# A change to a kernel

A Trainium2 kernel in raw Bass. Each change is traced through the code before it is run; then its result is given, and at the end why.

## The inputs

The reference program's inputs, by name, type and shape:

~~~text
x: float32 [8, 256, 256]
ctx_1024: float32 [8, 256, 256]
L0_xattn_Wq: float32 [256, 256]
L0_xattn_bq: float32 [256]
L0_xattn_Wk: float32 [256, 256]
L0_xattn_bk: float32 [256]
L0_xattn_Wv: float32 [256, 256]
L0_xattn_bv: float32 [256]
L0_xattn_Wo: float32 [256, 256]
L0_xattn_bo: float32 [256]
L0_ffn_router_w1: float32 [256, 128]
L0_ffn_router_w2: float32 [128, 16]
L0_ffn_w1: float32 [16, 256, 512]
L0_ffn_w2: float32 [16, 256, 512]
L0_ffn_w3: float32 [16, 512, 256]
L1_xattn_Wq: float32 [1024, 256]
L1_xattn_bq: float32 [1024]
L1_xattn_Wk: float32 [1024, 256]
L1_xattn_bk: float32 [1024]
L1_xattn_Wv: float32 [1024, 256]
L1_xattn_bv: float32 [1024]
L1_xattn_Wo: float32 [256, 1024]
L1_ffn_router_w: float32 [8, 256]
L1_ffn_w1: float32 [256, 3072]
L1_ffn_w2: float32 [3072, 256]
L2_ffn_ln_gamma: float32 [256]
L2_ffn_ln_beta: float32 [256]
L2_ffn_fc1_q: int32 [256, 1024]
L2_ffn_fc1_scales: float32 [2, 1024]
L2_ffn_fc1_bias: float32 [1024]
L2_ffn_fc2_q: int32 [1024, 256]
L2_ffn_fc2_scales: float32 [8, 256]
L2_ffn_fc2_bias: float32 [256]
L3_xattn_in_proj_weight: float32 [768, 256]
L3_xattn_in_proj_bias: float32 [768]
L3_xattn_out_proj_weight: float32 [256, 256]
L3_xattn_out_proj_bias: float32 [256]
L3_ffn_weight: float32 [256, 256]
L3_ffn_bias: float32 [256]
~~~

## The kernel

This version passes the check below. Parts that the changes do not touch are left out, as marked.

~~~python
from contextlib import ExitStack
import concourse.bass as bass
from concourse import mybir
P = 128
F32 = mybir.dt.float32
F32R = mybir.dt.float32r
I32 = mybir.dt.int32
U32 = mybir.dt.uint32
ALU = mybir.AluOpType
ACT = mybir.ActivationFunctionType
AX = mybir.AxisListType
B, S, D = 8, 256, 256
TILES = B * S // P
KC = D // P
TB = S // P
EPS = 1e-5
BANK = 512
def first(n):
    return isinstance(n, int) and n == 0
# ... lines 20 to 24 left out
def norm_stats(nc, dve, src, sem, buf, tile0, n, count, at=0):
    for j in range(n):
        last = nc.vector.bn_stats(buf.stats[:, at + j, :], src[:, tile0 + j, :])
    last.then_inc(sem["stats"], 1)
    dve.wait_ge(sem["stats"], count + 1)
    nc.vector.memset(buf.veps[:, at:at + n], EPS)
    for j in range(n):
        last = nc.vector.bn_aggr(buf.mv[:, at + j, :], buf.stats[:, at + j, :])
    last.then_inc(sem["aggr"], 1)
    dve.wait_ge(sem["aggr"], count + 1)
    nc.vector.tensor_tensor(buf.veps[:, at:at + n], buf.veps[:, at:at + n], buf.mv[:, at:at + n, 1], ALU.add).then_inc(sem["veps"], 1)
def norm_rstd(nc, pool, chip, sem, buf, n, count, at=0):
    pool.wait_ge(sem["veps"], count + 1)
    nc.gpsimd.tensor_tensor(buf.rstd[:, at:at + n], buf.veps[:, at:at + n], chip.minus_half[:, 0:n], ALU.pow).then_inc(sem["rstd"], 1)
def norm_apply(nc, dve, src, sem, buf, tile0, n, count, out, sem_out, at=0):
    dve.wait_ge(sem["rstd"], count + 1)
    for j in range(n):
        last = nc.vector.tensor_scalar(out[:, j, :], src[:, tile0 + j, :], buf.mv[:, at + j, 0:1], buf.rstd[:, at + j:at + j + 1],
                                       ALU.subtract, ALU.mult)
    last.then_inc(sem_out, 1)
def early_norms(nc):
    at = -(-nc.sbuf_base // 32) * 32
# ... lines 47 to 70 left out
    norm_apply(nc, dve, chip.x, sem, chip.early, g * GT, GT, g, chip.early.hn[:, g * GT:(g + 1) * GT, :], sem["hn"], g * GT)
def stage_semaphores(nc, chip, stage, names):
    sems = {name: nc.alloc_semaphore(name=f"{stage}_{name}") for name in names.split()}
    chip.sems.this_stage += sems.values()
    return sems
# ... lines 76 to 85 left out
def norm_buffers(nc, ctx, stage, n):
    buf = Bufs()
    buf.stats = ctx.enter_context(nc.sbuf_tensor(f"{stage}_stats", [P, n, 6], F32))
    buf.mv = ctx.enter_context(nc.sbuf_tensor(f"{stage}_mv", [P, n, 2], F32))
    buf.veps = ctx.enter_context(nc.sbuf_tensor(f"{stage}_veps", [P, n], F32))
    buf.rstd = ctx.enter_context(nc.sbuf_tensor(f"{stage}_rstd", [P, n], F32))
    return buf
def head_attention(nc, chip, stage, w, prefetch):
    H, HD = 16, 64
    SCALE = HD ** -0.5
    E = H * HD
    NCH = E // P
# ... lines 98 to 100 left out
    NPROB = 4
    NPB = 2
    LAG = 3
    CPR = BANK // S
    NKQ = NCH // CPR
    NV = TB * E // BANK
# ... lines 107 to 114 stand in the diff
    PER = [len(rounds[k::NPB]) for k in range(NPB)]
    def unit(u):
        c, qt = divmod(u, TB)
        return c, (2 * c, 2 * c + 1), qt
    def rows(h):
        return (slice(0, HD), slice(HD, P)) if h % 2 == 0 else (slice(HD, P), slice(0, HD))
# ... lines 121 to 127 stand in the diff
    with ExitStack() as ctx:
        def sb(name, shape, dt=F32):
            return ctx.enter_context(nc.sbuf_tensor(f"{stage}_{name}", shape, dt))
        def pb(name, shape):
            return ctx.enter_context(nc.psum_tensor(f"{stage}_{name}", shape, F32))
        nb = norm_buffers(nc, ctx, stage, TB)
        hn = sb("hn", [P, TB, D])
        hT_hi, hT_lo = sb("hT_hi", [P, KC, S], F32R), sb("hT_lo", [P, KC, S], F32R)
        ctxT = sb("ctxT", [P, KC, S])
        ctx_hi, ctx_lo = sb("ctx_hi", [P, KC, S], F32R), sb("ctx_lo", [P, KC, S], F32R)
        fresh = {what: [sb(f"{what}_fresh_{n}", [P, CPR, S], F32R) for n in ("hi", "lo")] for what in "kq"}
        k_hi = sb("k_hi", [P, H, S], F32R)
        k_lo = sb("k_lo", [P, H, S], F32R)
        q2 = sb("q2", [P, H, S], F32R)
        vb = sb("vb", [P, TB, E])
        prob = sb("prob", [P, NPROB, 2, S])
        probT = sb("probT", [P, 2, KC, 2, S])
        oT_hi = sb("oT_hi", [P, NCH, TB, P], F32R)
        oT_lo_late = sb("oT_lo", [P, NCH - w.oT_early, TB, P], F32R)
        nmax = sb("nmax", [P, NPROB, 2])
        rsum = sb("rsum", [P, NPROB, 2])
        rinv = sb("rinv", [P, NPROB, 2])
        ps_score = [pb(f"score{i}", [P, 2, S]) for i in range(NB)]
        ps_T = [pb(f"T{i}", [P, KC, 2, P]) for i in range(2)]
        ps_o = [pb(f"o{i}", [P, S]) for i in range(2)]
        ps_p = [pb(f"proj{i}", [P, BANK]) for i in range(NPB)]
        sem = stage_semaphores(nc, chip, stage,
                   "stats aggr veps rstd hn zeros proj0 proj1 out ctx ctx_hi ctx_lo hT_hi hT_lo k_hi k_lo "
                   "q_hi q_lo vb score nmax prob rinv probn T probT pv oT oT_lo Wo_hi Wo_lo xadd wload x x_rest "
                   "k_placed0 k_placed1 k_placed2 k_placed3 q_placed0 q_placed1 q_placed2 q_placed3 e_stats e_aggr e_veps e_rstd e_hn")
# ... lines 158 to 165 stand in the diff
        def consumed(f, name):
            if name == "hT":
                return sem["hT_lo"], f + 1
            what, i = name
            if what == "v":
                return sem["vb"], f * NV + i + 1
            return sem[what + "_lo"], f * NCH + (i + 1) * CPR
# ... lines 173 to 176 left out
        def _(sp):
            def context(f):
                if not first(f):
                    sp.wait_ge(sem["ctx_lo"], f)
                for kc in range(KC):
                    sp.dma_start(ctxT[:, kc, :], chip.ctxT_dram[kc * P:(kc + 1) * P, bass.ds(f * S, S)]).then_inc(sem["ctx"], 16)
            context(0)
            for s in range(chip.x_early, GROUPS):
# ... lines 185 to 198 stand in the diff
                    for name, f in rounds_at(s, b, more, delay=1):
                        if name != "hT" and name[0] != "v":
                            place(f, *name)
                    if s == LAG + 2 and part is not None:
# ... lines 203 to 211 stand in the diff
                places(b, True, b - 1 if b - 1 < prefetch.early_parts else None)
            n += prefetch.early_parts
            places(B - 1, False)
            sp.wait_ge(sem["vb"], B * NV)
            n += prefetch.behind(sp, sem["wload"])
            sp.wait_ge(sem["wload"], 16 * n)
# ... lines 218 to 228 stand in the diff
                return ps_p[r % NPB]
            def front(f, name):
                if name == "hT":
                    pe.wait_ge(sem["hn"], f + 1)
                else:
                    if name == ("k", 0):
                        pe.wait_ge(sem["ctx_lo"], f + 1)
                    if name == ("q", 0):
                        pe.wait_ge(sem["hT_lo"], f + 1)
                    W, W_hi, W_lo = weights[name[0]]
                ps = claim(f, name)
# ... lines 240 to 244 left out
                elif name[0] == "v":
                    half, j = divmod(name[1], TB)
# ... lines 247 to 250 left out
                else:
                    hi, lo = (ctx_hi, ctx_lo) if name[0] == "k" else (hT_hi, hT_lo)
# ... lines 253 to 259 left out
            def scores(b, u):
# ... lines 261 to 264 left out
                after(pe, sem["prob"], b * NU + u + 1 - NB)
# ... lines 266 to 269 left out
                last.then_inc(sem["score"], 1)
            def transposes(b, u):
                pe.wait_ge(sem["probn"], b * NU + u + 1)
                after(pe, sem["probT"], b * NU + u - 1)
# ... lines 274 to 276 left out
                last.then_inc(sem["T"], 1)
            def weighted_values(b, c):
                if c % (NCH // 2) == 0:
                    pe.wait_ge(sem["vb"], b * NV + (1 if c == 0 else 2) * TB)
                pe.wait_ge(sem["probT"], b * NU + TB * (c + 1))
# ... lines 282 to 294 left out
                after(pe, sem["xadd"], b)
# ... lines 296 to 302 left out
            def batch(b, more):
                for s in range(NU):
                    scores(b, s)
                    if s >= LAG:
                        transposes(b, s - LAG)
                    elif not first(b):
                        transposes(b - 1, NU + s - LAG)
                    if s == OUT_STEP and not first(b):
# ... lines 311 to 313 left out
                    elif s <= LAG and (NU + s - LAG) % TB == 0 and not first(b):
                        weighted_values(b - 1, (NU + s - LAG) // TB - 1)
                    for name, f in rounds_at(s, b, more):
# ... lines 317 to 323 stand in the diff
            batch(B - 1, False)
            for u in range(NU - LAG, NU + 1):
                if u < NU:
# ... lines 327 to 331 left out
        def _(dve):
            def context_low(f):
                dve.wait_ge(sem["ctx_hi"], f + 1)
# ... lines 335 to 354 stand in the diff
                elif name[0] == "v":
                    place_v(f, name[1])
                else:
                    for c in range(name[1] * CPR, (name[1] + 1) * CPR):
                        low_part(name[0], f, c)
            def largest(b, u):
                dve.wait_ge(sem["score"], b * NU + u + 1)
                nc.vector.tensor_reduce(nmax[:, u % NPROB, :], ps_score[u % NB][:, :, :], AX.X, ALU.max, negate=True).then_inc(sem["nmax"], 1)
            def normalise(b, u):
                dve.wait_ge(sem["prob"], b * NU + u + 1)
                nc.vector.reciprocal(rinv[:, u % NPROB, :], rsum[:, u % NPROB, :]).then_inc(sem["rinv"], 1)
                dve.wait_ge(sem["rinv"], b * NU + u + 1)
                for i in range(2):
                    last = nc.vector.tensor_scalar(prob[:, u % NPROB, i, :], prob[:, u % NPROB, i, :], rinv[:, u % NPROB, i:i + 1], None, ALU.mult)
# ... lines 369 to 373 left out
            def add(b):
                dve.wait_ge(sem["out"], b + 1)
                xt = chip.x[:, bass.ds(b * TB, TB), :]
                nc.vector.tensor_tensor(xt, xt, ps_p[OUT][:, :].rearrange("p (j d) -> p j d", j=TB), ALU.add).then_inc(sem["xadd"], 1)
# ... lines 378 to 386 left out
                            dve.wait_ge(sem["vb"], B * NV)
                        early_stats(nc, dve, chip, e_sem, g)
            def batch(b, more):
                for s in range(NU):
# ... lines 391 to 401 left out
                    if more and s == 0:
                        if first(b):
                            for back in chip.x_back[1:]:
                                dve.wait_ge(back, 16)
                        norm_stats(nc, dve, chip.x, sem, nb, (b + 1) * TB, TB, b + 1)
                    if more and s == 2:
                        norm_apply(nc, dve, chip.x, sem, nb, (b + 1) * TB, TB, b + 1, hn, sem["hn"])
                    if s == OUT_STEP + 1 and not first(b):
                        add(b - 1)
                    if not more:
                        norms_ahead(s)
                    if more and s == CTX_STEP:
# ... lines 414 to 421 stand in the diff
            with dve.Fori(1, B - 1) as b:
                batch(b, True)
            batch(B - 1, False)
# ... lines 425 to 430 left out
        def _(act):
            def context_high(f):
                act.wait_ge(sem["ctx"], 16 * KC * (f + 1))
                if not first(f):
                    act.wait_ge(*projected(f - 1, ("v", NV - 1)))
# ... lines 436 to 452 stand in the diff
                elif name[0] in "kq":
                    for c in range(name[1] * CPR, (name[1] + 1) * CPR):
                        high_part(name[0], f, c)
            def exponentials(b, u):
                act.wait_ge(sem["nmax"], b * NU + u + 1)
                for i in range(2):
                    last = nc.scalar.activation(prob[:, u % NPROB, i, :], ps_score[u % NB][:, i, :], ACT.Exp,
                                                bias=nmax[:, u % NPROB, i:i + 1], accum_out=rsum[:, u % NPROB, i:i + 1])
                last.then_inc(sem["prob"], 1)
            def keep_probT(b, u):
                c, hh, qt = unit(u)
                act.wait_ge(sem["T"], b * NU + u + 1)
                if qt == 0:
                    after(act, sem["pv"], b * NCH + c - 1)
                nc.scalar.copy(probT[:, c % 2, :, :, qt * P:(qt + 1) * P], ps_T[u % 2][:, :, :, :]).then_inc(sem["probT"], 1)
            def keep_output(b, c):
                act.wait_ge(sem["pv"], b * NCH + c + 1)
                nc.scalar.activation(oT_hi[:, c, :, :], ps_o[c % 2][:, :].rearrange("p (q s) -> p q s", q=TB), ACT.Identity,
                                     bias=w.bv[:, c:c + 1]).then_inc(sem["oT"], 1)
            def batch(b, more):
                for s in range(NU):
                    for name, f in rounds_at(s, b, more, delay=1):
                        read_round(f, name)
                    if s >= LAG:
                        keep_probT(b, s - LAG)
                    elif not first(b):
                        keep_probT(b - 1, NU + s - LAG)
                    exponentials(b, s)
                    if s > LAG and (s - LAG) % TB == 0:
                        keep_output(b, (s - LAG) // TB - 1)
                    elif s <= LAG and (NU + s - LAG) % TB == 0 and not first(b):
# ... lines 484 to 497 stand in the diff
            batch(B - 1, False)
            for u in range(NU - LAG, NU + 1):
                if u < NU:
                    keep_probT(B - 1, u)
                if u % TB == 0:
                    keep_output(B - 1, u // TB - 1)
        @block.gpsimd
# ... lines 505 to 512 stand in the diff
                norm_rstd(nc, pool, chip, sem, nb, TB, f)
            for g in range(chip.early_groups):
                early_rstd(nc, pool, chip, e_sem, g)
def narrow_head_attention(nc, chip, stage, w, prefetch, late=(), x_rest=(), linear=None, out=None, start=()):
    H, HD = 16, 16
    SCALE = HD ** -0.5
    E = H * HD
    NCH = E // P
    NPAIR = H // 2
    NT = B * NPAIR
    PPU = 4
# ... lines 524 to 529 left out
    NPT = 4
    NO = 4
    NV = 3
    NPROJ = 3
    LAG = 7
    HALF = 64
    K1, K2 = 3 * HD, 3 * HD + 2
    STRIP = 2 * HD
# ... lines 538 to 545 left out
    BLOCK, TOP, TINY = 32, 7.5, 1e-30
# ... lines 547 to 569 left out
    with ExitStack() as ctx:
        def sb(name, shape, dt=F32):
            return ctx.enter_context(nc.sbuf_tensor(f"{stage}_{name}", shape, dt))
        def pb(name, shape):
            return ctx.enter_context(nc.psum_tensor(f"{stage}_{name}", shape, F32))
        nb = norm_buffers(nc, ctx, stage, TB)
        hn = sb("hn", [P, TB, D])
        hT_hi, hT_lo = sb("hT_hi", [P, KC, S], F32R), sb("hT_lo", [P, KC, S], F32R)
        ctxT = sb("ctxT", [P, KC, S])
# ... lines 579 to 581 left out
        k_hi, k_lo, q_hi, q_lo = (sb(n, [P, NCH, S], F32R) for n in ("k_hi", "k_lo", "q_hi", "q_lo"))
        qa, ka = (sb(n, [P, RING, PPU, S], F32R) for n in ("qa", "ka"))
        vb = sb("vb", [P, NV, TB, H, STRIP])
        row_of_ones = sb("row_of_ones", [K2 - K1, S], F32R)
        probT = sb("probT", [P, NPT, 2, KC, S])
# ... lines 587 to 589 left out
        nmax = sb("nmax", [P, 2, TB, 2 * PPU])
        m_hi, m_lo = (sb(n, [2 * PPU, 2, S], F32R) for n in ("m_hi", "m_lo"))
        rinv = sb("rinv", [P, 2, 2 * TB * PPU])
# ... lines 593 to 600 left out
        sem = stage_semaphores(nc, chip, stage,
                               "stats aggr veps rstd hn ones bq W_hi W_lo ctx ctx_hi ctx_lo xbias wload late x_next x_rest "
                               "row_of_ones ka_ones x_first ident k_raw q_raw v_raw consts hTp qp kp vp mTp OTp BTp outp hT_hi hT_lo q_hi q_lo k_hi k_lo vb m_hi m_lo rinv on oT xadd "
                               "score nmax st exp pv osb qrow0 qrow1 qrow2 qrow3 krow0 krow1 krow2 krow3 mrow0 mrow1"
                               + (" e_stats e_aggr e_veps e_rstd e_hn" if start else "")
                               + (" l_stats l_aggr l_veps l_rstd l_hn amax qscale iscale v grid unit low big t_ up upp step rows_ "
# ... lines 607 to 610 left out
        consumed = {"hT": "hT_lo", "q": "q_lo", "k": "k_lo", "v": "vb", "mT": "m_lo", "OT": "on", "BT": "oT", "out": "xadd", "XT": "kept", "lin": "l_xadd"}
        ROWS = 2 * 3 * 16
        def placed(kind, u):
            return sem[f"{kind}row{u % RING}"], ROWS * (u // RING + 1)
        def three(a_hi, a_lo, b_hi, b_lo):
            return [(a, b, kc) for a, b in ((a_hi, b_hi), (a_hi, b_lo), (a_lo, b_hi)) for kc in range(KC)]
        def bank(kind, n):
            return ps_proj[BANK_OF[kind, n]]
        block = ctx.enter_context(nc.Block())
        @block.sync
        def _(sp):
# ... lines 622 to 625 left out
            def place(kind, u, parts=(0, 1, 2)):
                f, c = divmod(u, UPB)
                hi, lo, to = (q_hi, q_lo, qa) if kind == "q" else (k_hi, k_lo, ka)
                sp.wait_ge(sem[kind + "_lo"], f + 1)
                for t, part in enumerate((hi, lo, hi) if kind == "q" else (hi, hi, lo)):
                    for i in range(2 if t in parts else 0):
                        row = i * HALF + t * HD
                        sp.dma_start(to[row:row + HD, u % RING, :, :].bitcast(F32),
                                     part[i * HALF:(i + 1) * HALF, c, :].bitcast(F32)).then_inc(placed(kind, u)[0], 16)
# ... lines 635 to 672 left out
                    pe.wait_ge(sem["hn"], n + 1)
# ... lines 674 to 681 left out
                        pe.wait_ge(sem["hT_lo"], n + 1)
# ... lines 683 to 693 left out
                    pe.wait_ge(sem["nmax"], 2 * PPU * (n + 1))
# ... lines 695 to 733 left out
                        pe.wait_ge(sem["nmax"], 2 * (T - 1) + i + 1)
# ... lines 735 to 752 left out
                    last_s.then_inc(sem["score"], 1)
# ... lines 754 to 758 left out
                    pe.wait_ge(sem["vb"], f + 1)
# ... lines 760 to 785 left out
                dve.wait_ge(sem["hT_hi"], f + 1)
                nc.vector.tensor_tensor(hT_lo[:, :, :], bank("hT", f)[:, :].rearrange("p (k s) -> p k s", k=KC),
                                        hT_hi[:, :, :].bitcast(F32), ALU.subtract).then_inc(sem["hT_lo"], 1)
            def low_part(kind, f):
                lo, hi, bias = (k_lo, k_hi, w.bk) if kind == "k" else (q_lo, q_hi, w.bq)
                dve.wait_ge(sem[kind + "_hi"], f + 1)
# ... lines 792 to 806 left out
                nc.vector.reciprocal(rinv[:, u % 2, :], heads[:, :, HD]).then_inc(sem["rinv"], 1)
                after(dve, sem["BTp"], u - 1)
                dve.wait_ge(sem["rinv"], u + 1)
                nc.vector.tensor_tensor(on[:, u % 2, :, :].rearrange("p q (h d) -> p (q h) d", d=HD), heads[:, :, 0:HD],
                                        rinv[:, u % 2, :].unsqueeze(2).to_broadcast([P, 2 * TB * PPU, HD]), ALU.mult).then_inc(sem["on"], 1)
            def largest(t, i):
                u, j = divmod(t, PPU)
                if i == 0 and j == 0:
                    after(dve, sem["mTp"], u - 1)
                dve.wait_ge(sem["score"], 2 * t + i + 1)
                nc.vector.tensor_reduce(nmax[:, u % 2, :, i * PPU + j], ps_s[i][:, :, :], AX.X, ALU.max, negate=True).then_inc(sem["nmax"], 1)
            def add(b):
                if w.bo is not None:
                    dve.wait_ge(sem["xbias"], b + 1)
                dve.wait_ge(sem["outp"], b + 1)
                xt = chip.x[:, b * TB:(b + 1) * TB, :]
                nc.vector.tensor_tensor(xt, xt, bank("out", b)[:, :].rearrange("p (j d) -> p j d", j=TB), ALU.add).then_inc(sem["xadd"], 1)
# ... lines 824 to 845 left out
                    dve.wait_ge(sem["xadd"], i)
# ... lines 847 to 852 left out
                        dve.wait_ge(sem["wload"], 32)
# ... lines 854 to 911 left out
                        after(dve, sem["hTp"], f)
                        norm_apply(nc, dve, chip.x, sem, nb, f * TB, TB, f, hn, sem["hn"])
# ... lines 914 to 942 left out
                act.wait_ge(sem["hTp"], f + 1)
                after(act, sem["qp"], f)
                nc.scalar.copy(hT_hi[:, :, :], bank("hT", f)[:, :].rearrange("p (k s) -> p k s", k=KC)).then_inc(sem["hT_hi"], 1)
# ... lines 946 to 955 left out
                last.then_inc(sem[kind + "_hi"], 1)
# ... lines 957 to 1009 left out
            def place_first_queries():
                act.wait_ge(sem["q_hi"], 1)
                for t in (0, 2):
                    for i in range(2):
                        row = i * HALF + t * HD
                        act.dma_start(qa[row:row + HD, 0, :, :].bitcast(F32),
                                      q_hi[i * HALF:(i + 1) * HALF, 0, :].bitcast(F32)).then_inc(placed("q", 0)[0], 16)
# ... lines 1017 to 1049 left out
                    loads = prefetch(act, sem["wload"])
            act.wait_ge(sem["wload"], 16 * loads)
# ... lines 1052 to 1063 left out
                    pool.wait_ge(sem["hn"], b + 1)
# ... lines 1065 to 1067 left out
            def context_low(f):
                pool.wait_ge(sem["ctx_hi"], f + 1)
                nc.gpsimd.tensor_tensor(ctx_lo[:, :, :], ctxT[:, :, :], ctx_hi[:, :, :].bitcast(F32), ALU.subtract).then_inc(sem["ctx_lo"], 1)
# ... lines 1071 to 1113 left out
def expert_choice_ffn(nc, chip, stage, w, prefetch, heads):
# ... lines 1115 to 1122 left out
    with ExitStack() as ctx:
# ... lines 1124 to 1127 left out
        sb("early", [P, chip.early.words])
        nb, hn = chip.early, chip.early.hn
        E_G = chip.early_groups
        hT = sb("hT", [P, KC, B * S])
        routerT = sb("routerT", [P, B * S])
        prob = sb("prob", [P, S])
        nmax = sb("nmax", [P, 1])
        rsum = sb("rsum", [P, 1])
        rinv = sb("rinv", [P, 1])
        best = sb("best", [P, CAP])
        place = sb("place", [P, CAP], U32)
# ... lines 1139 to 1145 left out
        rows = hn[:, 0:2 * SLOTS, :].rearrange("p (q s) d -> p q s d", q=2)
        z = hn[:, 2 * SLOTS:4 * SLOTS, :].rearrange("p (q s) d -> p q s d", q=2)
        rowsT_hi, rowsT_lo = (sb(f"rowsT_{n}", [P, KC, SN], F32R) for n in ("hi", "lo"))
# ... lines 1149 to 1159 left out
        sem = stage_semaphores(nc, chip, stage,
                   "stats aggr veps rstd hn hTp hT hidden routerT logit top next nmax exp slotp slot "
                   "saved heads_hi heads_lo rows_due gathered0 gathered1 rowsTp rowsT up gate y y_hi y_lo rowsT_lo W_hi W_lo down weighted added wload raw")
# ... lines 1163 to 1173 left out
                    sp.wait_ge(sem["hn"], g - E_G + 1)
# ... lines 1175 to 1178 left out
                sp.dma_start(w.raw, chip.experts_dram[bass.ds(e * P, P), :]).then_inc(sem["raw"], 16)
# ... lines 1180 to 1190 left out
            def transpose_h(g):
                if g >= E_G:
                    pe.wait_ge(sem["hn"], g - E_G + 1)
                for kc in range(KC):
                    after(pe, sem["hT"], (g - 1) * KC + kc + 1)
                    for j in range(GT):
                        last = nc.tensor.transpose(ps_T[kc][:, j * P:(j + 1) * P], hn[:, g * GT + j, kc * P:(kc + 1) * P], chip.ident[:, :])
                    last.then_inc(sem["hTp"], 1)
# ... lines 1199 to 1375 left out
        def _(act):
            def keep_hT(g):
                for kc in range(KC):
                    act.wait_ge(sem["hTp"], g * KC + kc + 1)
                    nc.scalar.copy(hT[:, kc, g * GN:(g + 1) * GN], ps_T[kc][:, :]).then_inc(sem["hT"], 1)
# ... lines 1381 to 1478 left out
def context_attention(nc, chip, stage, prefetch, w, q):
    with ExitStack() as ctx:
        def sb(name, shape, dt=F32):
            return ctx.enter_context(nc.sbuf_tensor(f"{stage}_{name}", shape, dt))
        def pb(name, shape):
            return ctx.enter_context(nc.psum_tensor(f"{stage}_{name}", shape, F32))
        nb = norm_buffers(nc, ctx, stage, TB)
        hn = sb("hn", [P, TB, D])
        hT = sb("hT", [P, KC, S])
        ctxT = sb("ctxT", [P, KC, B * S])
        ctxr = sb("ctxr", [P, TILES, D])
        prob = sb("prob", [P, TB, S])
        probT = sb("probT", [P, KC, TB, P])
        nmax = sb("nmax", [P, TB])
        rsum = sb("rsum", [P, TB])
        rinv = sb("rinv", [P, TB])
        ps_h = pb("h", [P, KC, S])
# ... lines 1496 to 1502 stand in the diff
            def context(f):
                after(sp, sem["ctxT"], 16 * KC * f)
                after(sp, sem["ctxr"], 16 * f)
                for kc in range(KC):
                    sp.dma_start(ctxT[:, kc, bass.ds(f * S, S)], chip.ctxT_dram[kc * P:(kc + 1) * P, bass.ds(f * S, S)]).then_inc(sem["ctxT"], 16)
                sp.dma_start(ctxr[:, bass.ds(f * TB, TB), :], chip.ctx_dram[bass.ds(f * S, S), :].rearrange("(t p) d -> p t d", p=P)).then_inc(sem["ctxr"], 16)
# ... lines 1509 to 1511 left out
            for f in range(B):
                context(f)
                if f == B - 4:
                    raw = prefetch.first(sp, sem["raw"])
            sp.wait_ge(sem["ctxT"], 16 * KC * B)
            sp.wait_ge(sem["ctxr"], 16 * B)
            rest = prefetch.rest(sp, sem["wload"])
            sp.wait_ge(sem["raw"], 16 * raw)
            sp.wait_ge(sem["wload"], 16 * rest)
        @block.tensor
        def _(pe):
            def transpose_h(f):
                pe.wait_ge(sem["hn"], f + 1)
                after(pe, sem["hT"], f)
                for j in range(TB):
                    for kc in range(KC):
                        last = nc.tensor.transpose(ps_h[:, kc, j * P:(j + 1) * P], hn[:, j, kc * P:(kc + 1) * P], chip.ident[:, :])
                last.then_inc(sem["hTp"], 1)
            def scores(f):
                pe.wait_ge(sem["ctxT"], 16 * KC * (f + 1))
                pe.wait_ge(sem["hT"], f + 1)
                after(pe, sem["prob"], f - 1)
# ... lines 1534 to 1537 left out
                last.then_inc(sem["score"], 1)
            def transpose_prob(b):
                pe.wait_ge(sem["prob"], b + 1)
                after(pe, sem["probT"], b)
                for qt in range(TB):
                    for kc in range(KC):
                        last = nc.tensor.transpose(ps_T[:, kc, qt, :], prob[:, qt, kc * P:(kc + 1) * P], chip.ident[:, :])
                last.then_inc(sem["T"], 1)
            def values(b):
                pe.wait_ge(sem["ctxr"], 16 * (b + 1))
                pe.wait_ge(sem["probT"], b + 1)
                after(pe, sem["xadd"], b)
                for qt in range(TB):
                    for kc in range(KC):
                        last = nc.tensor.matmul(ps_o[:, qt, :], probT[:, kc, qt, :], ctxr[:, b * TB + kc, :], start=(kc == 0), stop=(kc == KC - 1))
# ... lines 1553 to 1570 stand in the diff
                        xt = chip.x[:, t, :]
                        last = nc.vector.scalar_tensor_tensor(xt, chip.pair_out[:, i, t, :], chip.share[:, i, t:t + 1], xt, ALU.mult, ALU.add)
                    last.then_inc(sem["taken"], 1)
                    dve.wait_ge(sem["taken"], 2 * f + i + 1)
            def stats(f):
                norm_stats(nc, dve, chip.x, sem, nb, f * TB, TB, f)
            def norm(f):
                after(dve, sem["hTp"], f)
                norm_apply(nc, dve, chip.x, sem, nb, f * TB, TB, f, hn, sem["hn"])
            def largest(f):
                dve.wait_ge(sem["score"], f + 1)
                nc.vector.tensor_reduce(nmax[:, :], ps_s[f % 2][:, :, :], AX.X, ALU.max, negate=True).then_inc(sem["nmax"], 1)
            def invert(b):
                dve.wait_ge(sem["prob"], b + 1)
                after(dve, sem["xadd"], b)
                nc.vector.reciprocal(rinv[:, :], rsum[:, :]).then_inc(sem["rinv"], 1)
            def add(b):
                dve.wait_ge(sem["rinv"], b + 1)
                dve.wait_ge(sem["out"], b + 1)
                for j in range(TB):
                    xt = chip.x[:, b * TB + j, :]
                    last = nc.vector.scalar_tensor_tensor(xt, ps_o[:, j, :], rinv[:, j:j + 1], xt, ALU.mult, ALU.add)
                last.then_inc(sem["xadd"], 1)
            for f in range(2):
                take(f)
# ... lines 1596 to 1625 stand in the diff
                nc.scalar.mul(hT[:, :, :], ps_h[:, :, :], float(D) ** -0.5).then_inc(sem["hT"], 1)
            def keep_prob(b):
                act.wait_ge(sem["nmax"], b + 1)
                after(act, sem["T"], b)
                after(act, sem["rinv"], b)
                for qt in range(TB):
                    last = nc.scalar.activation(prob[:, qt, :], ps_s[b % 2][:, qt, :], ACT.Exp, bias=nmax[:, qt:qt + 1],
                                                accum_out=rsum[:, qt:qt + 1])
                last.then_inc(sem["prob"], 1)
            def keep_probT(b):
                act.wait_ge(sem["T"], b + 1)
                nc.scalar.copy(probT[:, :, :, :], ps_T[:, :, :, :]).then_inc(sem["probT"], 1)
            for k, done in enumerate(chip.scattered):
                act.wait_ge(done, chip.all_scattered[k])
# ... lines 1640 to 1650 stand in the diff
            q.high_weights(act, 0)
# ... lines 1652 to 1658 stand in the diff
                if f == 5:
                    norm_rstd(nc, pool, chip, q.sem, q.nb, GT, 0)
GT = 4
GN = GT * P
GROUPS = TILES // GT
def quantised_front(nc, chip, ctx, stage, w):
    q = Bufs()
    F = 1024
    NF = F // P
    def sb(name, shape, dt=F32):
        return ctx.enter_context(nc.sbuf_tensor(f"{stage}_{name}", shape, dt))
    def pb(name, shape):
        return ctx.enter_context(nc.psum_tensor(f"{stage}_{name}", shape, F32))
    def semaphores(stage, names):
        return {name: nc.alloc_semaphore(name=f"{stage}_{name}") for name in names.split()}
    q.na = norm_buffers(nc, ctx, stage + "a", GT)
    q.nb = norm_buffers(nc, ctx, stage + "b", GT)
# ... lines 1676 to 1686 left out
    def transpose_h(pe, g):
        pe.wait_ge(sem["hn"], g + 1)
        for kc in range(KC):
            after(pe, sem["hT"], g * KC + kc + 1 - KC)
            for j in range(GT):
                last = nc.tensor.transpose(q.ps_h[kc][:, j * P:(j + 1) * P], q.hn[:, j, kc * P:(kc + 1) * P], chip.ident[:, :])
            last.then_inc(sem["hTp"], 1)
    def dequantise(n):
        raw, scale = ((w.q1, w.s1), (w.q2, w.s2))[n]
        nc.vector.scalar_tensor_tensor(q.W[n][:, :, :], raw, -128.0, scale, ALU.add, ALU.mult).then_inc(sem["dequant"], 1)
# ... lines 1697 to 1699 left out
    def low_h(dve, g):
        for kc in range(KC):
            dve.wait_ge(sem["hT_hi"], g * KC + kc + 1)
            nc.vector.tensor_tensor(q.hT_lo[:, kc, :], q.hT[:, kc, :], q.hT_hi[:, kc, :].bitcast(F32), ALU.subtract).then_inc(sem["hT_lo"], 1)
# ... lines 1704 to 1714 left out
    def keep_hT(act, g):
        for kc in range(KC):
            act.wait_ge(sem["hTp"], g * KC + kc + 1)
            after(act, sem["up"], g * NF)
            nc.scalar.activation(q.hT[:, kc, :], q.ps_h[kc][:, :], ACT.Identity, bias=w.beta[:, kc:kc + 1],
                                 scale=w.gamma[:, kc:kc + 1]).then_inc(sem["hT"], 1)
        for kc in range(KC):
            act.wait_ge(sem["hT"], g * KC + kc + 1)
            nc.scalar.copy(q.hT_hi[:, kc, :], q.hT[:, kc, :]).then_inc(sem["hT_hi"], 1)
# ... lines 1724 to 1726 left out
def quantised_ffn(nc, chip, stage, w, prefetch, q):
    F = 1024
    NF = F // P
    with ExitStack() as ctx:
        def sb(name, shape, dt=F32):
            return ctx.enter_context(nc.sbuf_tensor(f"{stage}_{name}", shape, dt))
        def pb(name, shape):
            return ctx.enter_context(nc.psum_tensor(f"{stage}_{name}", shape, F32))
        na, h, hT_hi, hT_lo, sa, sem = q.na, q.h, q.hT_hi, q.hT_lo, q.sa, q.sem
# ... lines 1736 to 1790 left out
            def add(g):
                dve.wait_ge(sem["xres"], g + 1)
                for i in range(2):
                    dve.wait_ge(sem["down"], g * 2 + i + 1)
                    xt = chip.x[:, bass.ds(g * GT + 2 * i, 2), :]
                    nc.vector.scalar_tensor_tensor(xt, ps_z[i][:, :, :], 0.5, xt, ALU.mult, ALU.add).then_inc(sem["xadd"], 1)
# ... lines 1797 to 1946 left out
            def transpose_h(g):
                if g >= E_G:
                    pe.wait_ge(sem["hn"], g - E_G + 1)
                for kc in range(KC):
                    after(pe, sem["hT"], (g - 1) * KC + kc + 1)
                    for j in range(GT):
                        last = nc.tensor.transpose(ps_T[kc][:, j * P:(j + 1) * P], hn[:, g * GT + j, kc * P:(kc + 1) * P], chip.ident[:, :])
                    last.then_inc(sem["hTp"], 1)
# ... lines 1955 to 1973 left out
            def invert():
                for c in range(NP):
                    if c % (NP // EQ) == 0:
                        pe.wait_ge(sem["col"], c // (NP // EQ) + 1)
                    last = nc.tensor.matmul(ps_pair, col[:, c, :], tile_of[:, c, :, :], start=(c == 0), stop=(c == NP - 1))
                last.then_inc(sem["pair"], 1)
# ... lines 1980 to 2159 left out
            def keep_hT(g):
                after(act, sem["routed"], g - 1)
                for kc in range(KC if g < GROUPS - 1 else 1):
                    act.wait_ge(sem["hTp"], g * KC + kc + 1)
                    nc.scalar.copy(hT[:, g % 2, kc, :], ps_T[kc][:, :]).then_inc(sem["hT"], 1)
# ... lines 2165 to 2479 left out
~~~

## The check

Each version is built for the chip and then run in the instruction-level simulator with its race detector on. The run must end, and the outputs must be finite and agree with the reference within bounds. A version can fail by a data race, a semaphore race, a deadlock, NaN or inf, wrong values, a read of memory that it has not written, or a refusal by the build. The simulator fills memory that was never written with NaN and refuses most reads of bytes that still belong to an earlier tile. The race detector takes semaphore waits and drains, with what follows from them, as order. Queue order serves between TensorE's matmuls and transposes, except in the row-tile case below; on another engine it does not order a compute instruction's write after an earlier compute instruction's read, whatever the distance. It also counts as data races, when nothing orders them, two engines on one PSUM bank and 32-partition quadrant, reads included; two matmuls from different row tiles of one tiling mode into one bank and quadrant; and two Pool instructions in which different Q7 cores both read or both write the same 16 partitions, the cores being counted from each operand's start partition. A wait on an engine's compute instruction covers its earlier compute instructions. Most reads of SBUF or PSUM bytes last written under another tensor's name are refused, padding included.

## Change 1, to the kernel above

~~~diff
--- before.py
+++ after.py
@@ -107,8 +107,9 @@
     STEP = {"hT": 6, ("k", 0): 7, ("q", 0): 8, ("k", 1): 10, ("q", 1): 11, ("v", 0): 12, ("k", 2): 13, ("v", 1): 14, ("q", 2): 15,
             ("k", 3): NU + 1, ("q", 3): NU + 2, ("v", 2): NU + LAG, ("v", 3): NU + LAG + 1}
     rounds = list(STEP)
-    early = ["hT", ("k", 0), ("q", 0)]
-    FIRST_STEP = {("k", 1): 0, ("q", 1): 0, ("v", 0): 1, ("k", 2): 1, ("v", 1): 2, ("q", 2): 2, ("k", 3): 3, ("q", 3): 3, ("v", 2): 4, ("v", 3): 4}
+    early = [("k", 0), "hT", ("v", 0), ("q", 0), ("v", 1), ("k", 1)]
+    FIRST_STEP = {("q", 1): 0, ("k", 2): 1, ("q", 2): 2, ("k", 3): 3, ("q", 3): 3, ("v", 2): 4, ("v", 3): 4}
+    first_rounds = early + list(FIRST_STEP)
     OUT_STEP = LAG + 2
     CTX_STEP = LAG + 3
     OUT = len(rounds) % NPB
@@ -121,7 +122,7 @@
     COPIES = {"k": 6, "q": 4}
     def rounds_at(s, b, more, delay=0):
         if first(b):
-            own = [name for name in rounds if name in FIRST_STEP and FIRST_STEP[name] + delay == s]
+            own = [name for name in first_rounds if name in FIRST_STEP and FIRST_STEP[name] + delay == s]
         else:
             own = [name for name in rounds if STEP[name] + delay == NU + s]
         return [(name, b) for name in own] + [(name, b + 1) for name in rounds if more and STEP[name] + delay == s]
@@ -158,8 +159,12 @@
         e_sem = {name: sem["e_" + name] for name in "stats aggr veps rstd hn".split()}
         weights = {"k": (w.WkT, w.Wk_hi, w.Wk_lo), "q": (w.WqT, w.Wq_hi, w.Wq_lo), "v": (w.WvT, w.Wv_hi, w.Wv_lo)}
         proj = (sem["proj0"], sem["proj1"])
+        def order(f):
+            return first_rounds if first(f) else rounds
+        def bank(f, name):
+            return ps_p[order(f).index(name) % NPB]
         def projected(f, name):
-            r = rounds.index(name)
+            r = order(f).index(name)
             return proj[r % NPB], f * PER[r % NPB] + r // NPB + 1
         def placed(f, what, i):
             return sem[f"{what}_placed{i}"], 16 * COPIES[what] * (f + 1)
@@ -185,14 +190,14 @@
                 sp.wait_ge(chip.landed[s], 16)
                 sp.dma_start(chip.x[:, s * GT:(s + 1) * GT, :], chip.x_rows.rearrange("(t p) d -> p t d", p=P)[:, s * GT:(s + 1) * GT, :]).then_inc(chip.x_back[s], 16)
             context(1)
-            def place(f, what, i):
+            def place(f, what, i, parts=("hi", "lo")):
                 sp.wait_ge(sem[what + "_lo"], f * NCH + (i + 1) * CPR)
                 hi, lo = fresh[what]
                 for half in range(2):
                     own, other = rows(half)
                     heads = slice(2 * CPR * i + half, 2 * CPR * (i + 1), 2)
                     copies = [(k_hi, own, hi), (k_hi, other, hi), (k_lo, own, lo)] if what == "k" else [(q2, own, hi), (q2, other, lo)]
-                    for to, at, part in copies:
+                    for to, at, part in copies if len(parts) == 2 else copies[1:]:
                         sp.dma_start(to[at, heads, :].bitcast(F32), part[own, :, :].bitcast(F32)).then_inc(placed(f, what, i)[0], 16)
             def places(b, more, part=None):
                 for s in range(NU):
@@ -203,9 +208,9 @@
                         prefetch.part(sp, sem["wload"], part)
                     if s == CTX_STEP and b + 2 < B:
                         context(b + 2)
-            sp.wait_ge(sem["zeros"], 1)
-            for what in "kq":
-                place(0, what, 0)
+            place(0, "k", 0)
+            place(0, "q", 0, parts=("lo",))
+            place(0, "k", 1)
             places(0, True)
             n = prefetch.beside(sp, sem["wload"])
             for b in range(1, B - 1):
@@ -218,11 +223,11 @@
         @block.tensor
         def _(pe):
             def claim(f, name):
-                r = rounds.index(name)
+                r = order(f).index(name)
                 if r >= NPB:
-                    pe.wait_ge(*consumed(f, rounds[r - NPB]))
+                    pe.wait_ge(*consumed(f, order(f)[r - NPB]))
                 elif not first(f):
-                    last_of_bank = rounds[r::NPB][-1]
+                    last_of_bank = order(f - 1)[r::NPB][-1]
                     pe.wait_ge(*consumed(f - 1, last_of_bank))
                     if r == OUT:
                         after(pe, sem["xadd"], f - 1)
@@ -317,7 +322,7 @@
                         front(f, name)
             for name in early:
                 front(0, name)
-            pe.wait_ge(sem["zeros"], 1)
+            pe.wait_ge(sem["zeros"], 2)
             batch(0, True)
             with pe.Fori(1, B - 1) as b:
                 batch(b, True)
@@ -335,20 +340,20 @@
                 nc.vector.tensor_tensor(ctx_lo[:, :, :], ctxT[:, :, :], ctx_hi[:, :, :].bitcast(F32), ALU.subtract).then_inc(sem["ctx_lo"], 1)
             def hT_low(f):
                 dve.wait_ge(sem["hT_hi"], f + 1)
-                nc.vector.tensor_tensor(hT_lo[:, :, :], ps_p[0][:, :].rearrange("p (k s) -> p k s", k=KC), hT_hi[:, :, :].bitcast(F32),
+                nc.vector.tensor_tensor(hT_lo[:, :, :], bank(f, "hT")[:, :].rearrange("p (k s) -> p k s", k=KC), hT_hi[:, :, :].bitcast(F32),
                                         ALU.subtract).then_inc(sem["hT_lo"], 1)
             def low_part(what, f, c):
                 if c % CPR == 0:
                     dve.wait_ge(sem[what + "_hi"], f * NCH + c + CPR)
-                k, o = rounds.index((what, c // CPR)) % NPB, c % CPR
+                ps, o = bank(f, (what, c // CPR)), c % CPR
                 (hi, lo), bias = fresh[what], (w.bk if what == "k" else w.bq)
-                nc.vector.scalar_tensor_tensor(lo[:, o, :], ps_p[k][:, o * S:(o + 1) * S], bias[:, c:c + 1], hi[:, o, :].bitcast(F32),
+                nc.vector.scalar_tensor_tensor(lo[:, o, :], ps[:, o * S:(o + 1) * S], bias[:, c:c + 1], hi[:, o, :].bitcast(F32),
                                                ALU.add, ALU.subtract).then_inc(sem[what + "_lo"], 1)
             def place_v(f, i):
                 dve.wait_ge(*projected(f, ("v", i)))
-                k, (half, j) = rounds.index(("v", i)) % NPB, divmod(i, TB)
+                half, j = divmod(i, TB)
                 at = slice(half * BANK, (half + 1) * BANK)
-                nc.vector.tensor_copy(vb[:, j, at], ps_p[k][:, :]).then_inc(sem["vb"], 1)
+                nc.vector.tensor_copy(vb[:, j, at], bank(f, ("v", i))[:, :]).then_inc(sem["vb"], 1)
             def read_round(f, name):
                 if name == "hT":
                     hT_low(f)
@@ -414,8 +419,8 @@
                         context_low(b + 1)
             dve.wait_ge(chip.x_back[0], 16)
             norm_stats(nc, dve, chip.x, sem, nb, 0, TB, 0)
+            context_low(0)
             norm_apply(nc, dve, chip.x, sem, nb, 0, TB, 0, hn, sem["hn"])
-            context_low(0)
             for name in early:
                 read_round(0, name)
             batch(0, True)
@@ -436,17 +441,17 @@
                 nc.scalar.copy(ctx_hi[:, :, :], ctxT[:, :, :]).then_inc(sem["ctx_hi"], 1)
             def hT_high(f):
                 act.wait_ge(*projected(f, "hT"))
-                nc.scalar.copy(hT_hi[:, :, :], ps_p[0][:, :].rearrange("p (k s) -> p k s", k=KC)).then_inc(sem["hT_hi"], 1)
+                nc.scalar.copy(hT_hi[:, :, :], bank(f, "hT")[:, :].rearrange("p (k s) -> p k s", k=KC)).then_inc(sem["hT_hi"], 1)
             def high_part(what, f, c):
                 act.wait_ge(*projected(f, (what, c // CPR)))
-                k, o = rounds.index((what, c // CPR)) % NPB, c % CPR
+                ps, o = bank(f, (what, c // CPR)), c % CPR
                 if o == 0:
                     if c > 0:
                         act.wait_ge(*placed(f, what, c // CPR - 1))
                     elif not first(f):
                         act.wait_ge(*placed(f - 1, what, NKQ - 1))
                 hi, bias = fresh[what][0], (w.bk if what == "k" else w.bq)
-                nc.scalar.activation(hi[:, o, :], ps_p[k][:, o * S:(o + 1) * S], ACT.Identity, bias=bias[:, c:c + 1]).then_inc(sem[what + "_hi"], 1)
+                nc.scalar.activation(hi[:, o, :], ps[:, o * S:(o + 1) * S], ACT.Identity, bias=bias[:, c:c + 1]).then_inc(sem[what + "_hi"], 1)
             def read_round(f, name):
                 if name == "hT":
                     hT_high(f)
@@ -484,14 +489,25 @@
                         keep_output(b - 1, (NU + s - LAG) // TB - 1)
                     if more and s == CTX_STEP:
                         context_high(b + 1)
-            for h in range(2):
+            def zeros(h):
                 own, other = rows(h)
                 finite = chip.ident[other, :].unsqueeze(1).unsqueeze(1).to_broadcast([HD, NCH, KC, P])
-                last = nc.scalar.activation(k_lo[other, :, :].rearrange("p (c h) (a b) -> p c h a b", h=2, b=P)[:, :, h, :, :], finite, ACT.Copy, scale=0.0)
-            last.then_inc(sem["zeros"], 1)
+                nc.scalar.activation(k_lo[other, :, :].rearrange("p (c h) (a b) -> p c h a b", h=2, b=P)[:, :, h, :, :], finite, ACT.Copy,
+                                     scale=0.0).then_inc(sem["zeros"], 1)
+            def place_first_queries():
+                act.wait_ge(sem["q_hi"], CPR)
+                for half in range(2):
+                    own, other = rows(half)
+                    act.dma_start(q2[own, slice(half, 2 * CPR, 2), :].bitcast(F32),
+                                  fresh["q"][0][own, :, :].bitcast(F32)).then_inc(placed(0, "q", 0)[0], 16)
             context_high(0)
+            zeros(0)
             for name in early:
                 read_round(0, name)
+                if name == "hT":
+                    zeros(1)
+                if name == ("q", 0):
+                    place_first_queries()
             batch(0, True)
             with act.Fori(1, B - 1) as b:
                 batch(b, True)
@@ -505,8 +521,8 @@
         def _(pool):
             chip.sems.clear_last_stage(nc)
             norm_rstd(nc, pool, chip, sem, nb, TB, 0)
+            norm_rstd(nc, pool, chip, sem, nb, TB, 1)
             nc.gpsimd.tensor_copy(w.Wo_hi, w.WoT).then_inc(sem["Wo_hi"], 1)
-            norm_rstd(nc, pool, chip, sem, nb, TB, 1)
             pool.wait_ge(sem["Wo_hi"], 1)
             nc.gpsimd.tensor_tensor(w.Wo_lo, w.WoT, w.Wo_hi.bitcast(F32), ALU.subtract).then_inc(sem["Wo_lo"], 1)
             with pool.Fori(2, B) as f:
@@ -1496,7 +1512,8 @@
         ps_s = [pb(f"s{i}", [P, TB, S]) for i in range(2)]
         ps_T = pb("T", [P, KC, TB, P])
         ps_o = pb("o", [P, TB, D])
-        sem = stage_semaphores(nc, chip, stage, "stats aggr veps rstd hn hTp hT score nmax prob T probT rinv out xadd ctxT ctxr wload raw taken")
+        sem = stage_semaphores(nc, chip, stage, "stats aggr veps rstd hn hTp hT score nmax prob T probT rinv out xadd ctxT ctxr wload raw shared paired taken")
+        DIRECT = 4
         block = ctx.enter_context(nc.Block())
         @block.sync
         def _(sp):
@@ -1553,18 +1570,27 @@
                 last.then_inc(sem["out"], 1)
             transpose_h(0)
             scores(0)
-            for b in range(B - 1):
-                transpose_h(b + 1)
-                scores(b + 1)
+            transpose_h(1)
+            for b in range(B):
                 transpose_prob(b)
+                if b + 1 < B:
+                    scores(b + 1)
+                if b + 2 < B:
+                    transpose_h(b + 2)
                 values(b)
                 if b == 5:
                     q.transpose_h(pe, 0)
-            transpose_prob(B - 1)
-            values(B - 1)
         @block.vector
         def _(dve):
+            def take_sum(f):
+                dve.wait_ge(sem["paired"], f - DIRECT + 1)
+                xt = chip.x[:, f * TB:(f + 1) * TB, :]
+                nc.vector.tensor_tensor(xt, xt, chip.pair_out[:, 0, f * TB:(f + 1) * TB, :], ALU.add).then_inc(sem["taken"], 1)
+                dve.wait_ge(sem["taken"], DIRECT + f + 1)
             def take(f):
+                if f >= DIRECT:
+                    take_sum(f)
+                    return
                 dve.wait_ge(chip.y_back[f], 32)
                 for i in range(2):
                     for t in range(f * TB, (f + 1) * TB):
@@ -1596,30 +1622,42 @@
                 stats(f)
                 norm(f)
             largest(0)
-            for b in range(B - 2):
-                take(b + 2)
-                invert(b)
-                stats(b + 2)
+            take(2)
+            stats(2)
+            norm(2)
+            invert(0)
+            take(3)
+            for b in range(B - 1):
                 largest(b + 1)
-                norm(b + 2)
+                if b + 3 < B:
+                    stats(b + 3)
+                if b == B - 2:
+                    dve.wait_ge(sem["raw"], 16 * 4)
+                    q.dequantise(0)
                 add(b)
+                if b == B - 2:
+                    q.low_h(dve, 0)
+                invert(b + 1)
+                if b + 3 < B:
+                    norm(b + 3)
+                if b + 4 < B:
+                    take(b + 4)
                 if b == 2:
                     norm_stats(nc, dve, chip.x, q.sa, q.na, 0, GT, 0)
                 if b == 3:
                     q.norm_x(dve, 0)
                 if b == 4:
                     q.norm_h(dve, 0)
-            invert(B - 2)
-            largest(B - 1)
-            dve.wait_ge(sem["raw"], 16 * 4)
-            q.dequantise(0)
-            add(B - 2)
-            q.low_h(dve, 0)
-            invert(B - 1)
             q.low_weights(dve, 0)
             add(B - 1)
         @block.scalar
         def _(act):
+            def weigh_pairs(f):
+                act.wait_ge(chip.y_back[f], 32)
+                for i in range(2):
+                    for t in range(f * TB, (f + 1) * TB):
+                        last = nc.scalar.activation(chip.pair_out[:, i, t, :], chip.pair_out[:, i, t, :], ACT.Copy, scale=chip.share[:, i, t:t + 1])
+                last.then_inc(sem["shared"], 1)
             def keep_hT(f):
                 act.wait_ge(sem["hTp"], f + 1)
                 after(act, sem["score"], f)
@@ -1640,11 +1678,16 @@
             for f in range(1, B):
                 chip.fetch_pairs(act, f)
             keep_hT(0)
+            keep_hT(1)
+            keep_prob(0)
             for b in range(B):
+                keep_probT(b)
+                if b + DIRECT < B:
+                    weigh_pairs(b + DIRECT)
                 if b + 1 < B:
-                    keep_hT(b + 1)
-                keep_prob(b)
-                keep_probT(b)
+                    keep_prob(b + 1)
+                if b + 2 < B:
+                    keep_hT(b + 2)
                 if b == 6:
                     act.wait_ge(sem["raw"], 16 * 4)
                     q.keep_hT(act, 0)
@@ -1652,7 +1695,13 @@
         @block.gpsimd
         def _(pool):
             chip.sems.clear_last_stage(nc)
+            def pair(f):
+                pool.wait_ge(sem["shared"], f - DIRECT + 1)
+                these = slice(f * TB, (f + 1) * TB)
+                nc.gpsimd.tensor_tensor(chip.pair_out[:, 0, these, :], chip.pair_out[:, 0, these, :], chip.pair_out[:, 1, these, :], ALU.add).then_inc(sem["paired"], 1)
             for f in range(B):
+                if f >= 3 and f + 1 < B:
+                    pair(f + 1)
                 norm_rstd(nc, pool, chip, sem, nb, TB, f)
                 if f == 4:
                     norm_rstd(nc, pool, chip, q.sa, q.na, GT, 0)
~~~

### Trace

1. Hunks in order.
- `early`, `FIRST_STEP`, `first_rounds`, `rounds_at`: the first frame's round order.
- `order`, `bank`, `projected`: bank and proj0/proj1 counts follow that order.
- `place` gains `parts`; SP loses its `zeros` wait and places k0, q0 low and k1.
- `claim`: previous user of ps_p[0] and ps_p[1]. PE waits zeros 2.
- DVE and ACT readers use `bank(f, ...)`; `context_low(0)` precedes `norm_apply`.
- ACT: `zeros(h)` in two parts, `place_first_queries` issues two q2 DMAs.
- Pool: `norm_rstd(..., 1)` moves before the Wo_hi copy.
- context_attention: semaphores shared and paired, DIRECT = 4; PE order changed; DVE gets `take_sum` and a deeper pipeline; ACT gets `weigh_pairs` and a new order; Pool gets `pair`.

2. First-frame banks. `first_rounds` is k0, hT, v0, q0, v1, k1, q1, k2, q2, k3, q3, v2, v3: 13 names, like `rounds`. Even indices use ps_p[0] (7 rounds), odd ones ps_p[1] (6), so `PER` = [7, 6] still holds. `claim(0, v0)` waits k_lo 2, q0 waits hT_lo 1, v1 waits vb 1, k1 waits q_lo 2, q1 waits vb 2. For frame 1, hT waits on v3 (vb 4) and k0 on v2 (vb 3). In the Fori, hT and k0 are claimed for f = b + 1 >= 2, where `order(f - 1)` is rightly `rounds`. The line that increments proj is left out; the verdict does not rest on it.

3. Are the first queries fully counted? ACT issues two own/hi DMAs after `act.wait_ge(sem["q_hi"], CPR)`, and SP issues `copies[1:]`, one per half, after q_lo 2. That is 4 * 16 = 64 = `16 * COPIES["q"]`. ACT's q1 writes to fresh q wait for all 64. The k1 round on ACT waits k_placed0 at 96, which SP's first `place` supplies with 6 DMAs. No cycle here.

4. Does dropping SP's zeros wait race? zeros(0) writes k_lo partitions 64-127 of even heads, zeros(1) partitions 0-63 of odd heads. The DMAs write k_lo only at `own`: 0-63 even, 64-127 odd. The bytes are disjoint, and PE's `wait_ge(sem["zeros"], 2)` covers both before scores.

5. Pool now waits veps 2 before Wo_hi. DVE produces it in batch 0, s = 0, and Wo is used for the output only from batch 1, so nothing circles. The rstd write for count 1 follows DVE's `norm_apply` of 0, since veps 2 covers it.

6. context_attention, takes. Frames 0-3 raise taken to 8; `take_sum(4)` waits 4 + 4 + 1 = 9, and frame 7 waits 12. `weigh_pairs(4..7)` raises shared 1..4, `pair(4..7)` raises paired 1..4, and `take_sum(f)` waits paired f - 3. Counts agree, and each in-place access to pair_out is ordered ACT, Pool, DVE.

7. Single buffers. `largest(b + 1)` overwrites nmax after `invert(b)` waited prob b + 1. `invert(b + 1)` follows xadd b + 1. probT is rewritten after T b + 1, which PE signals after `values(b - 1)`. These are ordered.

8. DVE against Pool, first trips. Before the loop DVE runs norms 0, 1, 2. Iteration b = 0 runs largest(1), stats(3), add(0), invert(1), norm(3), take(4). norm(3) needs rstd 4, from Pool f = 3 after `pair(4)`, which needs shared 1. ACT gives that after `keep_probT(0)`, which waits T 1, and PE signals it before scores(1). Trip 0 completes. Iteration b = 1 runs largest(2), stats(4), add(1), invert(2), norm(4), take(5); Pool f = 4 does `pair(5)` and `norm_rstd(..., 4)`, giving rstd 5, so norm(4) passes. take(5) needs paired 2, raised by that same `pair(5)`, and passes too.

9. What does Pool do next? Unchanged lines follow in iteration f = 4: `if f == 4: norm_rstd(nc, pool, chip, q.sa, q.na, GT, 0)`. Its first line is `pool.wait_ge(sem["veps"], count + 1)` on q.sa, hence q.sa veps >= 1. Only after it comes f = 5 with `pair(6)` and `norm_rstd(..., 5)`.

10. Who raises q.sa veps? DVE does, in `if b == 2: norm_stats(nc, dve, chip.x, q.sa, q.na, 0, GT, 0)`. In the new loop that stands after `norm(b + 3)` and `take(b + 4)`, so in trip b = 2 it comes after norm(5) and take(6). norm(5) calls `dve.wait_ge(sem["rstd"], 6)`, whose sixth increment is Pool's `norm_rstd(..., 5)`, behind the wait of step 9. take(6) also needs paired 3, from `pair(6)`, behind it as well.

11. Could the cycle be broken? stats(5) in the same trip raises the stage's own veps to 6, a different semaphore from q.sa's. Before the change, trip b = 2 ran norm(4), needing only rstd 5, and then the q.sa statistics; Pool's f == 4 position matched that. The change advances the norms by one frame and leaves Pool's position alone. Both engines execute their waits in stream order, so DVE waits rstd 6 and Pool waits q.sa veps 1 for ever. No printed line gives another increment of q.sa veps.

12. Remaining engines. At b = 2, PE `transpose_prob(2)`, `scores(3)`, `transpose_h(4)` and `values(2)` can finish. Then PE's `transpose_h(5)` lacks hn 6 and stops too. ACT's Copy with `scale=chip.share[...]` uses a [P,1] operand; the Trainium skill's ScalarE page allows a per-partition pointer scale.

13. Weighing: the attention hunks show no race, and the count arithmetic closes. The circular wait between DVE norm(5) and Pool's q.sa `norm_rstd` is certain on every schedule. The forecast is a hang in context_attention at b = 2.

Verdict before the run: it deadlocks (chance of passing: 3 in 100).

### Result

The version deadlocked.

~~~text
DeadlockException: Deadlock detected!
simulate(): machine quiescent with 24 timeline(s) still parked — deadlock:
  core 0 I-14587: parked on SemWait { wait: SyncWait { sync_type: semaphore, id: 151, ant_name: Some("a4_hn"), wait_mode: sem_ge_imm, wait_value: Some(6), wait_reg: None }, receive_overhead_ns: 12 }
  core 0 I-14829: parked on SemWait { wait: SyncWait { sync_type: semaphore, id: 150, ant_name: Some("a4_rstd"), wait_mode: sem_ge_imm, wait_value: Some(6), wait_reg: None }, receive_overhead_ns: 7 }
  core 0 I-15026: parked on SemWait { wait: SyncWait { sync_type: semaphore, id: 155, ant_name: Some("a4_nmax"), wait_mode: sem_ge_imm, wait_value: Some(5), wait_reg: None }, receive_overhead_ns: 4 }
[cut]
~~~

## Trying a fix

Steps 9 to 11 found it: `a4_rstd` at 6 is norm(5), `a4_hn` at 6 `transpose_h(5)`, `a4_nmax` at 5 `keep_prob(4)`; Pool's wait is cut off. Pool must follow the advanced norms; its `q.nb` turn, facing norm(6), likely repeats the slip. Moving both turns keeps DVE's order.

~~~diff
--- before.py
+++ after.py
@@ -1704,7 +1704,7 @@
                     pair(f + 1)
                 norm_rstd(nc, pool, chip, sem, nb, TB, f)
-                if f == 4:
+                if f == 5:
                     norm_rstd(nc, pool, chip, q.sa, q.na, GT, 0)
-                if f == 5:
+                if f == 6:
                     norm_rstd(nc, pool, chip, q.sem, q.nb, GT, 0)
 GT = 4
~~~

Pool now gives paired 3 and rstd 6 before waiting for the `q.sa` statistics, so trip b = 2 reaches them. Paired 4 and rstd 7 likewise precede the `q.nb` wait, which `q.norm_x` in trip b = 3 likely answers. Trip b = 4 then needs rstd 8 from f = 7. Counts and buffers stay as they were. The risk is a race or a later wait that the deadlock hid, perhaps in left-out lines. Chance of passing: 80 in 100.

The patched version passed the check.

The pass confirms that moving Pool's two one-off calls cures the circular wait, and shows no further fault behind it; the patched version was not run on a chip. No part of the change is given up: only the two positions in Pool's stream move. The second move was not tested alone, and its need rests on the unprinted body of `q.norm_x`, which the try marked as likely.

## Why change 1 failed

Each engine's waits stand in its own stream, so an increment placed behind a wait in the same stream cannot help to satisfy that wait. Before the change, trip 2 on DVE ran `norm(b + 2)`, which needed only rstd 5, before the q.sa statistics. A chip would hang too; the Trainium skill's page on debugging hangs names unsatisfiable semaphore waits as a cause.

The trace in hindsight. The forecast was right, and by the real cause: steps 9 and 10 decided it, and both hold. Step 12 foresaw PE stopping for want of the sixth hn, as the message shows. Step 5's claim about where Wo is used rested on left-out lines, and step 2 set aside the unprinted proj increment. The patched version passed with the `head_attention` hunks unchanged, which agrees with step 13; the order of the stages is not printed. The trace did not examine the q.nb call at `f == 5`, which the patched version also moves.

To carry over. When a change makes one engine's software pipeline run further ahead, check every one-off call pinned to a loop index on the engine that feeds it. List what each such call waits for, and whether the advanced engine raises that before or after it first waits for an increment that stands behind the call in the feeding engine's stream.
